# A change to a kernel

A Trainium2 kernel in raw Bass. Each change is traced through the code before it is run; then its result is given, and at the end why.

## The inputs

The reference program's inputs, by name, type and shape:

~~~text
L0_attn_x: float32 [4, 1024, 128]
L0_attn_w_down_q: float32 [64, 128]
L0_attn_w_down_kv: float32 [64, 128]
L0_attn_w_up_q: float32 [1024, 64]
L0_attn_w_up_k: float32 [1024, 64]
L0_attn_w_up_v: float32 [1024, 64]
L0_attn_w_out: float32 [128, 1024]
L0_attn_ln_scale: float32 [128]
L0_attn_ln_bias: float32 [128]
L0_ffn_router_kernel_DE: float32 [128, 8]
L0_ffn_kernel_gating_EDF: float32 [8, 128, 256]
L0_ffn_kernel_up_EDF: float32 [8, 128, 256]
L0_ffn_kernel_down_EFD: float32 [8, 256, 128]
~~~

## The kernel

This version passes the check below. Parts that the changes do not touch are left out, as marked.

~~~python
from contextlib import ExitStack
from itertools import count
import numpy as np
import concourse.bass as bass
from concourse import mybir
F32 = mybir.dt.float32
F16 = mybir.dt.float16
BF16 = mybir.dt.bfloat16
U32 = mybir.dt.uint32
I32 = mybir.dt.int32
ALU = mybir.AluOpType
ACT = mybir.ActivationFunctionType
AX = mybir.AxisListType.X
P = 128
B, S, D = 4, 1024, 128
H, DH = 16, 64
E, F = 8, 256
LN_EPS = 1e-5
ROPE_BASE = 10000.0
LOWEST = -3.0e38
SCALE = 1.0 / 8.0
TILES = S // P
HALF = 512
CHUNKS = S // HALF
HALF_TILES = HALF // P
PAIRS = H // 2
STEPS = 16
FT = F // P
VW = 130
VLO = VW - DH
GROUPS = PAIRS * B
LAST = GROUPS - 1
CHOICES = 2
UNIT = 256
UNIT_ROWS = UNIT // P
EARLY = B - 1
SORTED = (CHOICES * S * EARLY + E * (UNIT - 1)) // UNIT
COLUMNS = -(-SORTED // 4) * 4
MOST_UNITS = S * EARLY // UNIT
QUARTERS = S // UNIT
DENSE = QUARTERS * E
UNITS = SORTED + DENSE
W_SCALE = 64.0
DOWN_LAG = 2
SLOTS_IN = 8
ROWS_OUT = 4
IDS_AT_ONCE = 4
WEIGHT_PARTS = 4
PROJ = ((1, 0), (1, 1), (0, 0), (0, 1))
SCANS = 2 * TILES
SCORE_BANKS, JOB_BANKS = 3, 3
KEY_TILES = 2 * STEPS
LAG = 3
READY_PAIRS = 3
PROJ_STEPS = (0, 2, 4, 6)
ROPE_STEPS = (3, 5, 7, 9)
HIGH_STEPS = (4, 6, 8, 10)
DIFF_STEP = 8
LOW_ROTATED_STEPS = (11, 13)
ATTN_STEPS, OUT_STEPS, ADD_STEPS = (1, 5), (7, 9), (10, 14)
# ... lines 61 to 67 stand in the diff
STAT1_AT, MEANS1_AT, DEV1_AT, INV1_AT = ((2, 14), (2, 15)), (3, 1), (3, 2), (3, 4)
NORM_AT = ((3, 5), (3, 7), (3, 9), (3, 11))
Z_TURNS = ((3, 12), (3, 14))
HIGH_AT = ((3, 13), (3, 15))
LOGITS_AT, ROUTER_EXP_AT, CHOSEN_EXP_AT = (3, 15), (4, 0), (4, 11)
ROUTE_AT = ((3, 15), (4, 1), (4, 8), (4, 10), (4, 12), (4, 14), (4, 15), (5, 1))
LOW_AT = ((5, 12), (5, 14))
RANK_AT, PLACE_AT = (5, 8), (5, 10)
def front_at(b):
    k = 4 if b == 1 else 0
    return {("norm", 0): (k, 3), ("norm", 1): (k, 5), ("norm", 2): (k, 7), ("norm", 3): (k, 9), ("x", 0): (k, 11), ("x", 1): (k, 12),
            ("latent", 0): (k, 14), ("latent", 1): (k, 15), ("rows", 0): (6, 14)}
ROUTE = 16
ROUTE_PARTS = range(8)
FILLS = 17
def batch_of(g):
    return g // PAIRS
def jobs_in(g, s):
    jobs = []
    if g < LAST:
        jobs += [(0, ("diff", g + 1, s)), (2, ("base", g + 1, s))]
        if s == TURN_STEPS[0]:
            jobs.append((1, ("turn", g + 1, 0)))
    if g and s == TURN_STEPS[1]:
        jobs.append((1, ("turn", g, 1)))
    if g < LAST - 1 and s in PROJ_STEPS:
        jobs.append((3, ("proj", g + 2, PROJ_STEPS.index(s))))
    for c in range(CHUNKS):
        if g and s == ATTN_STEPS[c]:
            jobs.append((3, ("attn", g - 1, c)))
        if g and s == OUT_STEPS[c]:
            jobs.append((3, ("out", g - 1, c)))
    if g < PAIRS and s in (W_TURN_STEP, MIX_STEP):
        jobs.append((3, ("wturn" if s == W_TURN_STEP else "mix", g, 0)))
    epoch, at = g // PAIRS, (g % PAIRS, s)
    if epoch < B - 1:
        jobs += [(1, (kind, epoch + 1, half)) for (kind, half), when in front_at(epoch + 1).items()
                 if when == at and kind != "norm"]
    if epoch:
        for half in range(CHUNKS):
            if at == OUT_TURNS[half]:
                jobs.append((1, ("tokens", epoch - 1, half)))
            if at == AGAIN_TURNS[half]:
                jobs.append((1, ("again", epoch - 1, half)))
            if at == Z_TURNS[half]:
                jobs.append((1, ("input", epoch - 1, half)))
        if at == LOGITS_AT:
            jobs.append((1, ("logits", epoch - 1, 0)))
        if at == RANK_AT:
            jobs.append((1, ("rank", epoch - 1, 0)))
    return sorted(jobs, key=lambda job: job[0])
FRONT_PROJ = [[("proj", n, j) for j in range(4)] for n in range(2)]
FRONT_SCANS = [[(kind, 0, m) for m in range(TILES * a, TILES * (a + 1)) for kind in ("diff", "base")] for a in range(2)]
FRONT_TURNS = [("turn", 0, a) for a in range(2)]
FRONT_JOBS = FRONT_PROJ[0] + FRONT_PROJ[1] + FRONT_SCANS[0] + FRONT_TURNS[:1] + FRONT_SCANS[1] + FRONT_TURNS[1:]
IN_ORDER = FRONT_JOBS + [job for g in range(GROUPS) for s in range(STEPS) for _, job in jobs_in(g, s)]
# ... lines 124 to 130 stand in the diff
    of = pool_steps if step in pool_steps(g) else dve_steps
    return of is pool_steps, sum(len(of(k)) for k in range(g)) + of(g).index(step) + 1
def swap_slot(n, j):
    return j if n < 2 else j % 2
def swaps_in(n, j):
    return 32 * (n + 1) if n < 2 else 32 * (2 + 2 * (n - 2) + j // 2 + 1)
def quarter_before(n, j):
    if n == 0:
        return 0
    if n == 1 or (n == 2 and j < 2):
# ... lines 141 to 148 stand in the diff
DVE_RES, DVE_STAT0, DVE_INV0, DVE_ADD, DVE_STAT1, DVE_INV1, DVE_INPUT = 3, 4, 7, 8, 9, 12, (16, 17)
DVE_ROUTE = (18, 21, 22, 23, 24, 25, 26)
FINAL = ((0, range(TILES)), (1, range(TILES)), (EARLY, range(0, 4)), (2, range(0, 4)), (EARLY, range(4, 6)),
         (2, range(4, 8)), (EARLY, range(6, 8)))
FINAL_AT = (12, 22, 22, 28, 28, 31, 33)
FINAL_STEPS = 6
WEIGHED = [j for j, (n, _) in enumerate(FINAL) if n < EARLY]
def program(nc, x, w_pairs, w_out, w_down, ln_scale, ln_bias, router, w_gate, w_up, w_dn,
            rope_cos, rope_sin, identity, expert_rows, expert_ids, out):
    with ExitStack() as ctx:
        def sb(name, shape, dt=F32, where=ctx):
            return where.enter_context(nc.sbuf_tensor(name, shape, dt))
        def sem(name):
            return ctx.enter_context(nc.semaphore(name))
        slots_in = nc.dram_tensor("slots_in", (SORTED * UNIT, 2 * D), F16, kind="Internal").ap()
        clear_rows = 4 * UNIT
        slots_out = nc.dram_tensor("slots_out", (SORTED * UNIT, D), F32, kind="Internal").ap()
        x1_kept = nc.dram_tensor("x1_kept", (EARLY, P, TILES * D), F32, kind="Internal").ap()
        psum = ctx.enter_context(nc.psum_tensor("psum", [P, 8, HALF], F32))
        score_ps = [psum[:, i] for i in range(SCORE_BANKS)]
        bank = [psum[:, SCORE_BANKS + i] for i in range(JOB_BANKS)]
        outacc = psum[:, 6:8]
        latent_ps = psum[:, 0:2]
        turn_ps = psum[:, 6:8]
        first_rows_ps = psum[:, 2]
        gate_ps = [psum[:, i] for i in range(2)]
        up_ps = [psum[:, 2 + i] for i in range(2)]
        zt_ps = psum[:, 4].bitcast(F16)[:, 0:2 * UNIT]
        down_ps = psum[:, 5]
        side_ps = [psum[:, 6 + i] for i in range(2)]
        def flat(t):
            return t.rearrange("p a n -> p (a n)")
        ident = sb("ident", [P, P])
        ident_half = sb("ident_half", [P, P], F16)
        above = sb("above", [P, P], F16)
        ones = sb("ones", [P, P], F16)
        eps = sb("eps", [P, 1])
        eps_twice = sb("eps_twice", [P, 1])
        warm = sb("warm", [P, 1])
        spare = sb("spare", [P, 16])
        x_sb = sb("x_sb", [P, TILES, D])
        res_sb = sb("res_sb", [P, TILES, D])
        next_sb = sb("next_sb", [P, TILES, D])
        z_sb = res_sb
        zT = next_sb[:].rearrange("p t d -> p (t d)")
        z_rows = [sb(f"z_rows{b}", [P, TILES, 2 * D], F16) for b in range(EARLY)]
        x_next_sb = sb("x_next_sb", [P, TILES, D])
        hT_later = sb("hT_later", [P, S])[:]
        c_later = sb("c_later", [P, 2 * S], F16)[:]
        oacc = [sb(f"oacc{i}", [D, S]) for i in range(2)]
        moments_x = sb("moments_x", [P, B * TILES, 2])
        rstd_x = sb("rstd_x", [P, B * TILES])
        stats = sb("stats", [P, B * TILES, 6])
        sdev = sb("sdev", [P, B * TILES])
        var_y = sb("var_y", [P, B * TILES])
        rstd_y = sb("rstd_y", [P, B * TILES])
        sdev_y = sb("sdev_y", [P, B * TILES])
        router_sb = sb("router_sb", [D, E])
        ids_sb = sb("ids_sb", [P, TILES, E])
        lg = sb("lg", [P, TILES, E])
        lmax = sb("lmax", [P, TILES])
        lexp = sb("lexp", [P, TILES, E])
        lsum = sb("lsum", [P, TILES])
        lrec = sb("lrec", [P, TILES])
        pr = sb("pr", [P, TILES, E])
        top = sb("top", [P, TILES, 8])
        top_at = sb("top_at", [P, TILES, 8], U32)
        gap = sb("gap", [P, TILES])
        egap = sb("egap", [P, TILES])
        eden = sb("eden", [P, TILES])
        w_chosen = sb("w_chosen", [P, B, CHOICES, TILES])
        hots = sb("hots", [P, B, CHOICES, TILES, E])
        masks = sb("masks", [P, B, TILES, E], F16)
        mask_sum = sb("mask_sum", [P, E])
        mask_sums = sb("mask_sums", [P, B, E], F16)
        rank_parts = sb("rank_parts", [P, CHOICES, TILES, E])
        ranks = sb("ranks", [P, B, CHOICES, TILES])
        counts = sb("counts", [P, E])
        steps_of = sb("steps_of", [P, MOST_UNITS])
        over_step = sb("over_step", [P, E, MOST_UNITS])
# ... lines 229 to 369 left out
        out_ready, attn_taken, aT_hi_done = sem("out_ready"), sem("attn_taken"), sem("aT_hi_done")
        out_copied, out_added, last_added = sem("out_copied"), sem("out_added"), sem("last_added")
# ... lines 372 to 418 left out
        def _(sp):
# ... lines 420 to 521 left out
            for g in range(LAST):
# ... lines 523 to 536 left out
                if g == LAST - 1:
                    sp.wait_ge(proj_taken, 4 * GROUPS)
# ... lines 539 to 545 left out
                if g < LAST - 1:
# ... lines 547 to 550 left out
                if g < LAST - 1:
                    swap_rows(g + 2, 1)
                put_both(g + 1, 1)
                if g < LAST - 1:
# ... lines 555 to 558 left out
                if g < LAST - 1:
# ... lines 560 to 564 left out
            put_score(LAST, 1)
            put_rows(LAST, 1)
# ... lines 567 to 583 left out
        def _(pe):
# ... lines 585 to 665 left out
            def turn_tokens(n, half, dst):
                if n < EARLY:
                    pe.wait_ge(out_added, outputs_added(n))
# ... lines 669 to 733 left out
            def values(g, s, i, first):
                t = s % STEPS
# ... lines 736 to 788 left out
            def attend(g):
                for s in range(STEPS):
# ... lines 791 to 850 left out
            def beside_unit(unit):
                if unit == 0:
                    for c in range(CHUNKS):
                        turn_attention(LAST, side_ps[c], c)
                if unit == 1:
                    for c in range(CHUNKS):
                        project_out(LAST, side_ps[c], c)
# ... lines 858 to 882 left out
            for g in range(GROUPS):
                attend(g)
            for s in range(STEPS, STEPS + LAG):
                for i in range(2):
                    values(LAST, s - LAG, i, False)
            pe.wait_ge(probs_done, KEY_TILES * GROUPS)
            pe.wait_ge(turn_taken, 2 * GROUPS)
            pe.wait_ge(out_copied, 2 * LAST)
            pe.wait_ge(fills_done, FILLS)
            turn_unit(0)
            pe.wait_ge(stage_lo, WEIGHT_PARTS * 2)
            pe.wait_ge(stage_in[2], 16)
            columns = {}
            for unit in range(UNITS + DOWN_LAG):
                if unit + 1 < SORTED:
                    turn_unit(unit + 1)
                if unit < UNITS:
                    columns[unit] = column(unit)
                    gate_up(unit, columns[unit])
                if unit >= DOWN_LAG:
                    down(unit - DOWN_LAG, columns[unit - DOWN_LAG])
                if unit < UNITS:
                    beside_unit(unit)
        @block.scalar
        def _(act):
            def split_weights(pair):
                act.wait_ge(raw_in[pair % READY_PAIRS], 16 * (pair // READY_PAIRS + 1))
                act.activation(w_hi[:, pair], w_raw[pair % READY_PAIRS][:], ACT.Copy).then_inc(w_hi_done, 1)
            def part_heads(pair):
                act.wait_ge(w_turned_ready, pair + 1)
                if pair:
                    act.wait_ge(mix_ready, pair)
                src = bank[BANK_OF["wturn", pair, 0]]
                for h in range(2):
                    rows = slice(h * DH, (h + 1) * DH)
                    last = act.activation(wv_turned[rows, rows], src[rows, rows], ACT.Copy)
                last.then_inc(wv_done, 1)
            def split_output(pair):
                act.wait_ge(mix_ready, pair + 1)
                act.activation(wo_hi[:, pair], bank[BANK_OF["mix", pair, 0]][:, 0:D], ACT.Copy).then_inc(wo_hi_done, 1)
            def front_deviations(k):
                tiles = FRONT_TILES[k]
                act.wait_ge(ln_moments, k + 1)
                act.activation(sdev[:, tiles], moments_x[:, tiles, 1], ACT.Sqrt, bias=eps[:]).then_inc(ln_sdev, 1)
            def front_deviations_again(k):
                tiles = FRONT_TILES[k]
                act.wait_ge(ln_steps, 2 * k + 2)
                act.activation(sdev_y[:, tiles], var_y[:, tiles], ACT.Sqrt, bias=eps[:]).then_inc(y_sdev, 1)
            def scale_batch(b, half):
                act.wait_ge(n_turned, CHUNKS * b + (half + 1))
                if b >= 2:
                    act.wait_ge(rows_ready, b)
                src = turn_ps[:, half] if b == 0 else job_bank("x", b, half)
                act.activation(channels_of(b)[:, half * HALF:(half + 1) * HALF], src, ACT.Identity, scale=scale_sb[:],
                               bias=bias_sb[:]).then_inc(h_done, 1)
            def split_latents(b, half):
                act.wait_ge(c_ready, CHUNKS * b + (half + 1))
                if b >= 2:
                    act.wait_ge(c_in, 64 * b)
                src = latent_ps[:, half] if b == 0 else job_bank("latent", b, half)
                act.activation(latents_of(b)[:, half * HALF:(half + 1) * HALF], src, ACT.Copy).then_inc(c_hi_done, 1)
            def split_rows(b):
                act.wait_ge(rows_ready, b + 1)
                if b >= 2:
                    act.wait_ge(pv_done, STEPS * PAIRS * (b - 1))
                src = first_rows_ps if b == 0 else job_bank("rows", b, 0)
                act.activation(cv[b % 2][:, :, 0:DH], src.rearrange("p (t d) -> p t d", d=DH), ACT.Copy).then_inc(cv_hi_done, 1)
            def split_rotated(n, j):
                a, t = PROJ[j]
                cols = slice(t * HALF, (t + 1) * HALF)
                act.wait_ge(rope_sum, 4 * n + (j + 1))
                if n >= 2 and t == 0:
                    for h in range(2):
                        act.wait_ge(lone_in[h], 16 * (n - 1))
                        act.wait_ge(both_in[h], 64 * (n - 1))
                        act.wait_ge(score_in[h], 32 * (n - 1))
                act.activation(qk_hi[n % 2][a][:, cols], rotated(n, a, t), ACT.Copy).then_inc(qk_hi_done, 1)
            def look_ahead(n, m):
                act.wait_ge(diff_ready, SCANS * n + (m + 1))
                if n or m >= 2:
                    act.wait_ge(scan_done, SCANS * n + (m - 1))
                act.activation(ahead[m % 2][:], bank[BANK_OF["diff", n, m]], ACT.Relu).then_inc(ahead_done, 1)
            def split_attention(m, c, src=None):
                act.wait_ge(out_ready, 4 * m + (c + 1))
                if m == 0:
                    act.wait_ge(qk_lo_done, 4)
                act.activation(aT_hi[:, c * HALF:(c + 1) * HALF], bank[BANK_OF["attn", m, c]] if src is None else src,
                               ACT.Copy).then_inc(aT_hi_done, 1)
            def copy_projected(m, c):
                act.wait_ge(out_ready, 4 * m + (c + 3))
                act.activation(o_part[c][:], bank[BANK_OF["out", m, c]], ACT.Copy).then_inc(out_copied, 1)
            def exponent(g, s, i):
                tile = 2 * s + i
                act.wait_ge(scores_ready, g * KEY_TILES + (tile + 1))
                act.activation(probs[s % 4][:, i, :], score_ps[tile % SCORE_BANKS], ACT.Exp,
                               scale=SCALE).then_inc(probs_done, 1)
            def deviations(k, n):
                act.wait_ge(mv_done[k], n + 1)
                if k == 1:
                    act.activation(ln_dev[k][:], ln_var[:], ACT.Sqrt, bias=eps_twice[:]).then_inc(dev_done[k], 1)
                else:
                    act.activation(ln_dev[k][:], mv_of(k, n)[:, :, 1], ACT.Sqrt, bias=eps[:]).then_inc(dev_done[k], 1)
            def copy_input(n, half):
                act.wait_ge(z_turned, CHUNKS * n + (half + 1))
                if n:
                    act.wait_ge(logits_ready, n)
                act.activation(zT[:, half * HALF:(half + 1) * HALF], job_bank("input", n, half), ACT.Copy).then_inc(z_copied, 1)
            def split_rows_to_send(n, half):
                tiles = slice(half * HALF_TILES, (half + 1) * HALF_TILES)
                act.wait_ge(z_done, CHUNKS * n + (half + 1))
                act.activation(z_rows_of(n)[:, tiles, 0:D], z_sb[:, tiles, :], ACT.Copy).then_inc(z_hi_done, 1)
            def router_exp(n):
                act.wait_ge(route_dve, ROUTE * n + 2)
                act.activation(lexp[:], lg[:], ACT.Exp).then_inc(route_act, 1)
            def chosen_exp(n):
                act.wait_ge(route_dve, ROUTE * n + 7)
                act.activation(egap[:], gap[:], ACT.Exp).then_inc(route_act, 1)
            def split_expert_weights(k, part):
                act.wait_ge(stage_in[k], 16)
                if k == part == 0:
                    act.wait_ge(rope_sum, 4 * GROUPS)
                    act.wait_ge(qk_lo_done, 2 * GROUPS)
                    act.wait_ge(k_diff_done, GROUPS)
                    act.wait_ge(scan_done, SCANS * GROUPS)
                experts = slice(part * E // WEIGHT_PARTS, (part + 1) * E // WEIGHT_PARTS)
                act.activation(wgu_hi_of[k][:, experts, :], stage[k][:].rearrange("p (e f) -> p e f", f=F)[:, experts, :], ACT.Copy,
                               scale=W_SCALE).then_inc(stage_hi, 1)
            def beside(g, s):
                epoch, r = divmod(g, PAIRS)
                n, b = epoch - 1, epoch + 1
                if epoch:
                    if (r, s) == DEV0_AT:
                        deviations(0, n)
                    if (r, s) == DEV1_AT:
                        deviations(1, n)
                    if (r, s) in Z_TURNS:
                        copy_input(n, Z_TURNS.index((r, s)))
                    if (r, s) in HIGH_AT:
                        split_rows_to_send(n, HIGH_AT.index((r, s)))
                    if (r, s) == ROUTER_EXP_AT:
                        router_exp(n)
                    if (r, s) == CHOSEN_EXP_AT:
                        chosen_exp(n)
                if b < B:
                    when = front_at(b)
                    for half in range(CHUNKS):
                        if (r, s) == when["x", half]:
                            scale_batch(b, half)
                        if (r, s) == when["latent", half]:
                            split_latents(b, half)
                    if (r, s) == when["rows", 0]:
                        split_rows(b)
                if g == LAST and 1 <= s <= 2 * WEIGHT_PARTS:
                    split_expert_weights(*divmod(s - 1, WEIGHT_PARTS))
            def attend(g):
                for s in range(STEPS):
                    exponent(g, s, 0)
                    if g < LAST:
                        look_ahead(g + 1, s)
                    exponent(g, s, 1)
                    for c in range(CHUNKS):
                        if g and s == ATTN_STEPS[c]:
                            split_attention(g - 1, c)
                        if g and s == OUT_STEPS[c]:
                            copy_projected(g - 1, c)
                    if g < LAST - 1 and s in HIGH_STEPS:
                        split_rotated(g + 2, HIGH_STEPS.index(s))
                    if g < PAIRS and s == W_TURN_STEP:
                        part_heads(g)
                    if g < PAIRS and s == MIX_STEP:
                        split_output(g)
                    if g < PAIRS - READY_PAIRS and s == WEIGHTS_STEP:
                        split_weights(g + READY_PAIRS)
# ... lines 1056 to 1071 left out
            def beside_unit(unit):
                if unit == 0:
                    for c in range(CHUNKS):
                        split_attention(LAST, c, side_ps[c])
# ... lines 1076 to 1142 left out
            for g in range(GROUPS):
# ... lines 1144 to 1158 left out
        def _(dve):
# ... lines 1160 to 1257 left out
            def normalise_values(g, half):
                h, qh = half % 4 // 2, half % 2
                acc = outacc[:, half % 2, 0:4 * VLO].rearrange("p (q n) -> p q n", n=VLO)
                dve.wait_ge(pv_done, g * STEPS + 4 * half + 4)
# ... lines 1262 to 1266 left out
            def lagged(g, s, finishes):
                if (s >= 1 or finishes) and s <= STEPS and (s - 1) % STEPS in dve_steps(g if s else g - 1):
# ... lines 1269 to 1413 left out
            def beside(g, s):
# ... lines 1415 to 1449 left out
                if g == LAST and 2 <= s <= 2 * WEIGHT_PARTS + 1:
                    low_weights(*divmod(s - 2, WEIGHT_PARTS))
            def attend(g):
                for s in range(STEPS):
# ... lines 1454 to 1456 left out
                    if g < LAST:
# ... lines 1458 to 1463 left out
                    if g < LAST - 1 and s in PROJ_STEPS:
                        rotate(g + 2, PROJ_STEPS.index(s))
                    if g < LAST - 1 and s == DIFF_STEP:
# ... lines 1467 to 1502 left out
            def add_last(c):
                cols = slice(c * HALF, (c + 1) * HALF)
                dve.wait_ge(out_ready, 4 * LAST + (c + 3))
                dve.wait_ge(out_added, CHUNKS * LAST)
                dve.tensor_tensor(oacc[EARLY % 2][:, cols], oacc[EARLY % 2][:, cols], side_ps[c], ALU.add).then_inc(last_added, 1)
            def beside_unit(unit):
                if unit == 0:
                    for c in range(CHUNKS):
                        split_attention(LAST, c, side_ps[c])
# ... lines 1512 to 1610 left out
            for g in range(GROUPS):
                attend(g)
            for s in (STEPS, STEPS + 3):
                lagged(LAST, s, True)
# ... lines 1615 to 1631 left out
        def _(pool):
# ... lines 1633 to 1653 left out
            def add_projected(m, c):
# ... lines 1655 to 1657 left out
                if m % PAIRS:
                    pool.tensor_tensor(total, total, o_part[c][:], ALU.add).then_inc(out_added, 1)
                else:
# ... lines 1661 to 1664 left out
                    pool.tensor_copy(total, o_part[c][:]).then_inc(out_added, 1)
# ... lines 1666 to 1713 left out
            def beside(g, s):
# ... lines 1715 to 1721 left out
                for (n, t, k), at in zip(SENT, SEND_AT):
# ... lines 1723 to 1728 left out
            def attend(g):
                for s in range(STEPS):
                    if s and s - 1 in pool_steps(g):
                        low(g, s - 1)
                    elif s == 0 and g and STEPS - 1 in pool_steps(g - 1):
                        low(g - 1, STEPS - 1)
# ... lines 1735 to 1737 left out
                    if g < LAST - 1:
# ... lines 1739 to 1772 left out
            for g in range(GROUPS):
                attend(g)
            if STEPS - 1 in pool_steps(LAST):
                low(LAST, STEPS - 1)
# ... lines 1777 to 1835 left out
~~~

## The check

Each version is built for the chip and then run in the instruction-level simulator with its race detector on. The run must end, and the outputs must be finite and agree with the reference within bounds. A version can fail by a data race, a semaphore race, a deadlock, NaN or inf, wrong values, a read of memory that it has not written, or a refusal by the build. The simulator fills memory that was never written with NaN and refuses most reads of bytes that still belong to an earlier tile. The race detector takes semaphore waits and drains, with what follows from them, as order. Queue order serves between TensorE's matmuls and transposes, except in the row-tile case below; on another engine it does not order a compute instruction's write after an earlier compute instruction's read, whatever the distance. It also counts as data races, when nothing orders them, two engines on one PSUM bank and 32-partition quadrant, reads included; two matmuls from different row tiles of one tiling mode into one bank and quadrant; and two Pool instructions in which different Q7 cores both read or both write the same 16 partitions, the cores being counted from each operand's start partition. A wait on an engine's compute instruction covers its earlier compute instructions. Most reads of SBUF or PSUM bytes last written under another tensor's name are refused, padding included.

## Change 1, to the kernel above

~~~diff
--- before.py
+++ after.py
@@ -61,7 +61,8 @@
 TURN_STEPS = (9, 1)
 W_TURN_STEP, MIX_STEP, WEIGHTS_STEP = 10, 12, 9
 DVE_STEPS = (2, 4, 6, 8, 10, 12)
-LATE_DVE_STEPS = (0, 2, 3, 5, 7, 8, 10, 11, 13, 14)
+LATE_DVE_STEPS = {GROUPS - 3: (2, 4, 6, 8, 10, 13, 15), GROUPS - 2: (0, 1, 2, 3, 5, 6, 7, 8, 9, 11, 12, 13, 14, 15),
+                  GROUPS - 1: tuple(range(STEPS))}
 OUT_TURNS = ((1, 10), (1, 12))
 STAT0_AT, MEANS0_AT, DEV0_AT, INV0_AT = ((1, 14), (1, 15)), (2, 1), (2, 2), (2, 4)
 AGAIN_TURNS = ((2, 10), (2, 12))
@@ -124,7 +125,7 @@
 BANK_OF = {job: k % JOB_BANKS for k, job in enumerate(IN_ORDER)}
 BEFORE = {job: IN_ORDER[k - JOB_BANKS] if k >= JOB_BANKS else None for k, job in enumerate(IN_ORDER)}
 def dve_steps(g):
-    return LATE_DVE_STEPS if g >= LAST - 1 else DVE_STEPS
+    return LATE_DVE_STEPS.get(g, DVE_STEPS)
 def pool_steps(g):
     return tuple(s for s in range(STEPS) if s not in dve_steps(g))
 def low_parts_done(g, step):
@@ -141,8 +142,9 @@
         return 4 * (n - 1) + j + 1
     return 4 * n + j - 1
 SENT = [(b, t, k) for b in range(EARLY) for t in range(TILES) for k in range(CHOICES)]
-SEND_AT = ([(LAST - 2, s) for s in range(12, STEPS)]
-           + [(g, s) for g in (LAST - 1, LAST) for s in range(STEPS) for _ in range(2 if s % 3 == 1 or s == STEPS - 1 else 1)])
+SEND_AT = ([(LAST - 2, s) for s in (11, 12, 13, 14, 15, 15)]
+           + [(LAST - 1, s) for s in range(STEPS) for _ in range(2 if s % 3 == 0 and s else 1)]
+           + [(LAST, s) for s in range(14) for _ in range(1 + s % 2)])
 assert len(SEND_AT) == len(SENT)
 PE_TOKENS, PE_AGAIN, PE_INPUT, PE_LOGITS = 3, 8, 15, 18
 ACT_DEV0, ACT_DEV1, ACT_INPUT, ACT_REXP, ACT_CEXP = 6, 11, (15, 16), 20, 24
~~~

### Trace

1. The diff, in order.
   - Hunk 1: `LATE_DVE_STEPS` becomes a dictionary over groups 29, 30 and 31. It decides which engine runs `low` on a step.
   - Hunk 2: `dve_steps(g)` looks up that dictionary. `pool_steps` stays the complement. The counts of `low_parts_done` follow.
   - Hunk 3: `SEND_AT` places the 48 row sends on other Pool steps, the first at (29, 11) and the last at (31, 13).
   - No buffer, shape, bank, operand or semaphore is added.

2. Partition of steps. GROUPS = 4 × 8 = 32, so LAST = 31.
   - Group 28 keeps (2,4,6,8,10,12) on Vector and ten steps on Pool.
   - Group 29: Vector takes 7, (2,4,6,8,10,13,15); Pool takes 9, (0,1,3,5,7,9,11,12,14).
   - Group 30: Vector takes 14, Pool takes (4, 10).
   - Group 31: Vector takes 16, Pool none.
   - Every step has exactly one owner, because `pool_steps` is `s not in dve_steps(g)`.

3. Do the semaphore targets follow? `sum(len(of(k)) for k in range(g)) + of(g).index(step) + 1` recomputes them. Before group 29, Vector has 29 × 6 = 174. Step (29, 2) waits for 175 and (29, 15) for 181. (30, 0) waits for 182 and (30, 15) for 195. (31, 0) waits for 196 and (31, 15) for 211. For Pool, 290 come before group 29. (29, 14) waits for 299, (30, 4) for 300 and (30, 10) for 301. `index` on the empty Pool tuple of group 31 is never reached, since the owner is picked first.

4. Step 15 is new on Vector. Does anything lose it?
   - Pool: `elif s == 0 and g and STEPS - 1 in pool_steps(g - 1)`. At g = 29 this is true, because group 28's step 15 is Pool's. At g = 30 and 31 it is false. The tail test `STEPS - 1 in pool_steps(LAST)` is false.
   - Vector: `(s >= 1 or finishes) and s <= STEPS and (s - 1) % STEPS in dve_steps(g if s else g - 1)`. At s = 0, g = 30, step 15 of group 29 matches if `finishes` is true. The tail `for s in (STEPS, STEPS + 3): lagged(LAST, s, True)` gives s = 16, so step 15 of group 31 matches. At s = 19 the low part is skipped by `s <= STEPS`.
   - The argument passed as `finishes` within `attend` is left out. The printed wrap to `g - 1` has a purpose only at s = 0, and that needs `finishes` true for g > 0. No printed line contradicts this.

5. Could Vector wait on itself? Values of step t are issued on the tensor queue at step t + 3, after low part t. Vector runs that low part at t + 1. `normalise_values` waits for `g * STEPS + 4 * half + 4`; for half 3 of group 31 that is 512, which needs low part 15. The tail runs s = 16 with that low part before s = 19. A middle trip has half 0, which needs step 3's low part, run at s = 4. The order leaves no cycle among the printed lines.

6. Is a `probs` slot overwritten while another engine reads it? `exponent` writes `probs[s % 4]` after only `scores_ready`. Slot 0 of group 30 is read by the low part of step 0 and rewritten at step 4. Values of step 0, which need that low part, are issued on the tensor queue at step 3, ahead of the scores of step 4. The Trainium skill's PSUM page states that matmuls start and complete in program order. So the score increment covers those values, whichever engine ran the low part. At the wrap, step 15 of group 29 is in slot 3, rewritten at step 3 of group 30. Its values are issued at step 2. The slot is safe. The low-part output and its reuse wait are in omitted lines and cannot be judged.

7. Count of sends. SENT = 3 × 8 × 2 = 48. New: 6 + (16 + 5, doubled at 3, 6, 9, 12, 15) + (14 + 7) = 6 + 21 + 21 = 48. The assertion holds. The positions rise, so `zip` keeps the order, and a repeated (29, 15) matches two entries.

8. Is a first send at (29, 11) too early? Group 29 is epoch 3, place 5. `PLACE_AT` is (5, 10), one step earlier, and `RANK_AT` is (5, 8). Vector reaches step 10 needing tensor work that depends on Pool low parts up to about step 7, issued before Pool's step 11. No loop arises. Sends 0 to 15 carry batch 0. Batch 2's rows are entries 32 to 47: entries 6 to 26 fall in group 30, so 32 lands in group 31, after `LOW_AT` (5, 14) of group 29. The send waits themselves are left out.

9. Removed low parts in group 31: could expert weights overwrite qk too soon? `split_expert_weights` names its waits on `rope_sum`, `qk_lo_done`, `k_diff_done` and `scan_done`. None is a Pool low count.

10. Weighing. The riskiest change is step 15 on Vector across a group boundary. The wrap expression and the tail call cover it, and `low_parts_done` retargets the wait. What remains rests on omitted lines, chiefly `finishes`. The forecast is a pass.

Verdict before the run: it passes the check (chance of passing: 82 in 100).

### Result

The version failed with a data race.

~~~text
RaceCondition: Single-core race (core 0)
WRITE(o_part1) without proper synchronization with prior op READ(o_part1) which is Pool instruction #626, but this WRITE is only synchronized with Pool instructions through #621.
Prior Instruction I-36270 :  PL TensorTensor wait:S[out_copied]>=60 out=[dt.float32@oacc1_set+512:[[1024, 128], [1, 512]]] in=[dt.float32@oacc1_set+512:[[1024, 128], [1, 512]], dt.float32@o_part1_set:[[512, 128], [1, 512]]] op=AluOpType.add  update:S[out_added]++1
Current Instruction I-29241 : ACT Activation wait:S[out_ready]>=124 out=[dt.float32@o_part1_set:[[512, 128], [1, 512]]] in=[dt.float32@psum_set+2560:[[4096, 128], [1, 512]], 0, 1, 0] func=ActivationFunctionType.Copy  update:S[out_copied]++1
~~~

## Trying a fix

The message orders the Activation's write of `o_part1` after Pool only through #621, while Pool's add #626 reads that buffer. `out_ready` >= 124 is `copy_projected(30, 1)`; `out_copied` >= 60 on Pool marks the add for (29, 1), at (30, 14). `copy_projected` has no wait on Pool; its order came indirectly, through low parts that tensor work awaited. Before the change Pool owned (30, 15), run after that add. Now `GROUPS - 2` leaves Pool (4, 10), and `GROUPS - 1` leaves none. Its last low part, (30, 10), runs at step 11, likely #621. The repair must order reuse after the add. Waiting for `CHUNKS * m` adds in `copy_projected` covers both buffers for every m and keeps the new split; moving a step back to Pool would undo part of it.

~~~diff
--- before.py
+++ after.py
@@ -973,4 +973,6 @@
             def copy_projected(m, c):
                 act.wait_ge(out_ready, 4 * m + (c + 3))
+                if m:
+                    act.wait_ge(out_added, CHUNKS * m)
                 act.activation(o_part[c][:], bank[BANK_OF["out", m, c]], ACT.Copy).then_inc(out_copied, 1)
             def exponent(g, s, i):
~~~

For m = 30 the wait is for 60 adds, the last being (29, 1), the reported reader. The add for (m, 0) follows `copy_projected(m, 0)`, hence its wait, so its increment is ordered after those counted and makes no semaphore race. The adds awaited need copies of the previous group, not of this one, so no cycle shows. The remaining risk is another buffer in omitted lines that relied on Pool's late low parts. A pass is more likely than not. Chance of passing: 75 in 100.

The patched version passed the check.

The pass confirms that ordering the copy after Pool's adds closes the reported race and deadlocks nothing; the patched version was not run on a chip. It cures the fault and keeps the whole step split. Chunk 0 waits for the previous chunk 1 add too, which its own buffer does not need; `CHUNKS * (m - 1) + (c + 1)` would be exact. That #621 is the last low part was a guess, marked likely. That tensor work awaited the low parts also rests on left-out lines; the message shows only that nothing after #621 reached the writer.

## Why change 1 failed

The deciding rule, in the check, is that a write after another engine's read needs a chain of waits. Before the change, Pool's low parts for step 15 of group 30 and steps 1 and 4 of group 31 followed the add and, as inferred from left-out tensor waits, supplied that chain before `OUT_STEPS[1]` = 9. The Trainium skill's architecture page calls unsynchronised concurrent access a real hazard, so a late Pool could add overwritten data on a chip (not run).

The trace in hindsight. What step 9 says of `split_expert_weights` holds, but it asked too little. It noticed "Removed low parts in group 31", tested only that function, and closed because none of its waits "is a Pool low count". The lows' other service, publishing Pool's earlier reads to other engines, was never asked about. Step 6 followed the tensor queue's order for `probs` and stopped there. Step 10 went wrong: it called step 15 on Vector the riskiest change, left the rest to omitted lines though the unguarded copy and the add are printed, and forecast a pass.

The printed code was enough to raise the alarm. `copy_projected` had one wait, on `out_ready`, and `pool.tensor_tensor(total, total, o_part[c][:], ALU.add)` reads what it rewrites. The call of `add_projected` is left out, but `ADD_STEPS` gives 14 for chunk 1, and step 2 had listed Pool's remaining steps. Placing 14 beside the last low's step 11 shows the gap. The patched version bears this out. The counts in steps 3 and 7 recount correctly.

To carry over. When work moves off an engine, list that engine's other accesses whose order to another engine came only through that work. Check that the signal of each access itself, or of a later compute instruction on its engine, still reaches the conflicting access through waits.
